# A change to a kernel

A Trainium2 kernel in Tile for eight cores. Each change is traced through the code before it is run; then its result is given, and at the end why.

## The inputs

From the reference program:

~~~python
kernel_name = 'mk_prb_d2_jaxref_r8_97765e'
~~~

The reference program's inputs, by name, type and shape, before any split over the cores:

~~~text
L0_attn_x: bfloat16 [4, 1024, 128]
L0_attn_wq: bfloat16 [128, 128]
L0_attn_aq: bfloat16 [16, 128]
L0_attn_bq: bfloat16 [128, 16]
L0_attn_wk: bfloat16 [128, 128]
L0_attn_ak: bfloat16 [16, 128]
L0_attn_bk: bfloat16 [128, 16]
L0_attn_wv: bfloat16 [128, 128]
L0_attn_av: bfloat16 [16, 128]
L0_attn_bv: bfloat16 [128, 16]
L0_attn_wo: bfloat16 [128, 128]
L0_attn_ao: bfloat16 [16, 128]
L0_attn_bo: bfloat16 [128, 16]
L0_ffn_Wr: bfloat16 [128, 8]
L0_ffn_W1: bfloat16 [8, 128, 512]
L0_ffn_W2: bfloat16 [8, 512, 128]
L0_ffn_W3: bfloat16 [8, 128, 512]
L1_attn_W: bfloat16 [768, 128]
L1_attn_b: bfloat16 [768]
L1_attn_Wd: bfloat16 [128, 256]
L1_ffn_gate_w: bfloat16 [128, 8]
L1_ffn_gate_b: bfloat16 [8]
L1_ffn_w1: bfloat16 [8, 128, 512]
L1_ffn_b1: bfloat16 [8, 512]
L1_ffn_w2: bfloat16 [8, 512, 128]
L1_ffn_b2: bfloat16 [8, 128]
~~~

## The kernel

This version passes the check below. Parts that the changes do not touch are left out, as marked.

~~~python
import concourse.bass as bass
from concourse import mybir
from concourse.masks import make_identity
AF = mybir.ActivationFunctionType
ALU = mybir.AluOpType
BF = mybir.dt.bfloat16
F32 = mybir.dt.float32
U32 = mybir.dt.uint32
AX = mybir.AxisListType
ET = mybir.EngineType
GROUPS = [
    [(0, 0, 512)],
# ... lines 13 to 19 left out
def kernel(tc, ins, outs):
    nc = tc.nc
    V, S, G, T = nc.vector, nc.scalar, nc.gpsimd, nc.tensor
    with tc.sbuf_pool(name="cst", bufs=1) as cst, tc.sbuf_pool(name="wk", bufs=2) as wk:
        _body(tc, nc, V, S, G, T, cst, wk, ins, outs)
def _body(tc, nc, V, S, G, T, cst, wk, ins, outs):
    ins = {k: v[tuple(slice(None) for _ in v.shape)] for k, v in ins.items()}
    def sb(name, shape, dt=F32):
        return cst.tile(list(shape), dt, name=name)
    ld = nc.sync.dma_start
# ... lines 30 to 34 left out
    W1 = sb("W1", [128, 8, 512], BF)
    W3 = sb("W3", [128, 8, 512], BF)
    W2 = sb("W2", [128, 8, 4, 128], BF)
    U1 = sb("U1", [128, 8, 512], BF)
    U2 = sb("U2", [128, 8, 4, 128], BF)
    x_src = ins["L0_attn_x"].rearrange("b (m h q c) d -> (b h) m q (c d)", h=2, q=16, c=4)
    for h in range(2):
        [nc.scalar, nc.sync][h].dma_start(out=x_all[:, 4 * h:4 * h + 4, :].rearrange("p c d -> p (c d)"), in_=x_src[h])
    def ld_w(i):
        n = "kqvo"[i]
# ... lines 45 to 61 stand in the diff
    wd = sb("wd", [128, 256], BF)
    ld(out=wd[:], in_=ins["L1_attn_Wd"])
    gb_b = sb("gb_b", [128, 8], BF)
    ld(out=gb_b[:], in_=ins["L1_ffn_gate_b"].unsqueeze(0).partition_broadcast(128).rearrange("p o e -> p (o e)"))
    b2_b = sb("b2_b", [16, 128], BF)
    for k in range(2):
        ld(out=b2_b[8 * k:8 * k + 8], in_=ins["L1_ffn_b2"])
    bg_b = sb("bg_b", [128, 6], BF)
# ... lines 70 to 76 stand in the diff
    make_identity(nc, id_f[:])
    id_b = sb("id_b", [128, 128], BF)
    G.tensor_copy(id_b[:], id_f[:])
    msk2 = sb("msk2", [128, 2, 64], BF)
    G.memset(msk2[:], 1.0)
    G.affine_select(out=msk2[:], in_=msk2[:], pattern=[[64, 2], [1, 64]], compare_op=ALU.is_ge, fill=0.0, base=0, channel_multiplier=-1)
# ... lines 83 to 87 left out
    kmask = sb("kmask", [128, 4])
    msk = sb("msk", [128, 1, 64], BF)
# ... lines 90 to 93 left out
        V.tensor_scalar(out=rs, in0=mv, scalar1=1e-5, scalar2=None, op0=ALU.add)
        S.activation(rs, rs, AF.Ln)
        S.activation(rs, rs, AF.Exp, scale=-0.5)
    def ln_apply(eng, out, x, m, r):
        eng.tensor_scalar(out=out, in0=x, scalar1=m, scalar2=r, op0=ALU.subtract, op1=ALU.mult)
    def router(lg, x32, wr, name, bias=None, eps=False, use_tanh=False):
        l = sb(name + "l", [128, 4, 8])
        if bias is None:
            V.tensor_copy(l[:], lg[:])
        else:
            V.tensor_tensor(out=l[:], in0=lg[:], in1=bias.unsqueeze(1).broadcast_to([128, 4, 8]), op=ALU.add)
        mx = sb(name + "mx", [128, 4, 8])
        ix = sb(name + "ix", [128, 4, 8], U32)
        for c in range(4):
            V.max(out=mx[:, c, :], in_=l[:, c, :])
        ex = sb(name + "ex", [128, 4, 8])
        V.tensor_tensor(out=ex[:], in0=mx[:], in1=mx[:, :, 0:1].broadcast_to([128, 4, 8]), op=ALU.subtract)
        for c in range(4):
            V.max_index(out=ix[:, c, :], in_max=mx[:, c, :], in_values=l[:, c, :])
        ixf = sb(name + "ixf", [128, 4, 2])
        V.tensor_copy(ixf[:], ix[:, :, 0:2])
        cb = sb(name + "cb", [128, 4, 8])
        cb2 = sb(name + "cb2", [128, 4, 8])
        io = iota8[:].unsqueeze(1).broadcast_to([128, 4, 8])
        for k, t in ((0, cb), (1, cb2)):
            V.tensor_tensor(out=t[:], in0=io, in1=ixf[:, :, k:k + 1].broadcast_to([128, 4, 8]), op=ALU.is_equal)
        yield
        if use_tanh:
            S.activation(ex[:], ex[:], AF.Tanh, scale=0.5)
        else:
            S.activation(ex[:], ex[:], AF.Exp)
        yield
        if use_tanh:
            om = sb(name + "om", [128, 4, 8])
            V.tensor_scalar(out=om[:], in0=ex[:], scalar1=-1.0, scalar2=1.0, op0=ALU.mult, op1=ALU.add)
            V.reciprocal(om[:], om[:])
            V.scalar_tensor_tensor(out=ex[:], in0=ex[:], scalar=1.0, in1=om[:], op0=ALU.add, op1=ALU.mult)
        den = sb(name + "den", [128, 4, 1])
        V.tensor_tensor(out=den[:], in0=ex[:, :, 0:1], in1=ex[:, :, 1:2], op=ALU.add)
        if eps:
            sm = sb(name + "sm", [128, 4, 1])
            V.reduce_sum(out=sm[:], in_=ex[:], axis=AX.X)
            V.scalar_tensor_tensor(out=den[:], in0=sm[:], scalar=1e-9, in1=den[:], op0=ALU.mult, op1=ALU.add)
        V.reciprocal(den[:], den[:])
        w = sb(name + "w", [128, 4, 2])
        V.tensor_tensor(out=w[:], in0=ex[:, :, 0:2], in1=den[:].broadcast_to([128, 4, 2]), op=ALU.mult)
        for k, t in ((0, cb), (1, cb2)):
            V.tensor_tensor(out=t[:], in0=t[:], in1=w[:, :, k:k + 1].broadcast_to([128, 4, 8]), op=ALU.mult)
        V.tensor_tensor(out=cb[:], in0=cb[:], in1=cb2[:], op=ALU.add)
        yield cb
    cbd = nc.dram_tensor("cbd", [8, 512], F32)
    with tc.manual_schedule(engines={ET.Activation, ET.PE, ET.DVE, ET.Pool, ET.SP}):
# ... lines 146 to 148 left out
        V.reduce_sum(out=kmask[:], in_=id_f[:].rearrange("p (i j d) -> p j i d", j=4, d=8), axis=AX.XY)
# ... lines 150 to 154 left out
        G.memset(perm[:], 0.0)
        for k in range(2):
            G.tensor_copy(perm[:, k, :].rearrange("p (i jj r) -> p i jj r", jj=2, r=16)[:, :, :, 0:8], id_b[:].rearrange("p (i k jj d) -> p k i jj d", k=2, jj=2, d=8)[:, k])
        V.reduce_sum(out=den01[:, 0:1], in_=id_f[:].rearrange("p (a t r) -> p t a r", t=2, r=8)[:, 1], axis=AX.XY)
        V.tensor_scalar(out=den01[:, 1:2], in0=den01[:, 0:1], scalar1=-1.0, scalar2=1.0, op0=ALU.mult, op1=ALU.add)
        for t in range(2):
            G.tensor_copy(dperm[:].rearrange("p (a t r) -> p t a r", t=2, r=8)[:, t], id_f[:].rearrange("p (a t r) -> p t a r", t=2, r=8)[:, 1])
# ... lines 162 to 172 stand in the diff
            def warm(n):
                for _ in range(n):
                    T.matmul(wmt[0][:, 0:128], lhsT=id_b[:], rhs=id_b[:], start=True, stop=True)
# ... lines 176 to 178 left out
            def fold_a(lo, hi, ev):
                bt = bank("bt", (16, 4, 128), BF)
                fold_t.append(bt)
                for i in range(lo, hi):
                    T.transpose(bt[:, i, :], b4[:, i, :], id_b[:])
                ev(bT[:, lo:hi], bt[:, lo:hi])
            def fold_b(lo, hi, ev):
                wt = bank("wt", (128, 4, 128))
                for i in range(lo, hi):
                    T.matmul(wt[:, i, :], lhsT=w4[:, i, :], rhs=id_b[:], start=True, stop=False)
                    T.matmul(wt[:, i, :], lhsT=a4[:, i, :], rhs=bT[:, i, :], start=False, stop=True)
                ev(WT[:, lo:hi], wt[:, lo:hi])
            def s_16th(o, i):
                S.activation(o, i, AF.Copy, scale=1.0 / 16)
            def v_16th(o, i):
# ... lines 194 to 202 left out
            for h in range(2):
                lo, hi = 4 * h, 4 * h + 4
# ... lines 205 to 208 left out
                ln_rs(mva[:, lo:hi, 1:2], rsa[:, lo:hi])
                if h == 0:
                    s_16th(bT[:, 0:2], fold_t[0][:, 0:2])
            V.scalar_tensor_tensor(out=nmr[:, 0:2], in0=mva[:, 0:2, 0:1], scalar=-1.0, in1=rsa[:, 0:2], op0=ALU.mult, op1=ALU.mult)
            for c in range(2):
                S.activation(xna[:, c, :], x_all[:, c, :], AF.Identity, bias=nmr[:, c, :], scale=rsa[:, c, :])
# ... lines 215 to 221 stand in the diff
                pta = bank("pta", (128, 4, 128), BF)
                for c in range(4):
                    T.transpose(pta[:, c, :], xna[:, 4 * h + c, :], id_b[:])
                V.tensor_copy(xaT[:, h, :].rearrange("d (p c) -> d c p", c=4), pta[:])
                warm(3)
            xo16 = sb("xo16", [128, 512], BF)
            KT = sb("KT", [128, 1024], BF)
            KTm = sb("KTm", [128, 4, 1024], BF)
            def kview(t, h):
                return t.rearrange("d (m h r) -> d m h r", h=2, r=64)[:, :, h, :]
            pks = []
            for h in range(2):
# ... lines 234 to 339 stand in the diff
            xn = sb("xn", [128, 4, 128])
            xo32 = sb("xo32", [128, 4, 128])
            wr = sb("wr", [128, 2, 8])
            WgT = sb("WgT", [128, 6, 128], BF)
            WdT = sb("WdT", [128, 2, 128], BF)
            Wo = sb("Wo", [128, 2, 128], BF)
            y_sb = sb("y_sb", [128, 4, 128])
            cns, st8 = [], {}
            def own():
                V.tensor_copy(x_own[:], x_all[:, bass.ds(4 * h_v, 4), :])
                V.tensor_copy(mvo[:], mva[:, bass.ds(4 * h_v, 4), 0:1])
                V.tensor_copy(rso[:], rsa[:, bass.ds(4 * h_v, 4), :])
# ... lines 352 to 359 stand in the diff
                    T.transpose(pt[:, c, :], xn[:, c, :], id_f[:])
                V.tensor_copy(xo32[:], pt[:])
            def values(n):
                pv = bank("pv", (128, 4, 128))
                for k in range(4):
                    kb = 4 * n + k
                    for h in range(2):
                        T.matmul(pv[64 * h:64 * h + 64, k, :], lhsT=xaT[:, h, 64 * kb:64 * kb + 64], rhs=WT[:, 2, :], start=True, stop=True)
                pvr = pv[:].rearrange("p k (i j d) -> p k i j d", j=4, d=8)
                for j in range(4):
                    o = 16 * (j % 2)
                    V.tensor_copy(vaug[:, 4 * n:4 * n + 4, j, :, o:o + 8], pvr[:, :, :, j, :])
            def ktm(j):
                V.tensor_scalar(out=KTm[:, j, :], in0=KT[:], scalar1=kmask[:, j:j + 1], scalar2=None, op0=ALU.mult)
            def logits0(lo, hi):
                if lo == 0:
                    st8["lg"] = bank("lgt", (128, 4, 8))
# ... lines 377 to 383 stand in the diff
                    ld(out=U1[:, e:e + 4], in_=ins["L1_ffn_w1"][e:e + 4].rearrange("e d f -> d e f"))
                    ld(out=U2[:, e:e + 4], in_=ins["L1_ffn_w2"][e:e + 4].rearrange("e (p b) d -> p e b d", b=4))
            def router_act():
                next(st8["r"])
            def router_end():
                st8["cb"] = next(st8["r"])
            def combine_bcast():
                cbT_p = bank("cbT_p", (8, 4, 128))
# ... lines 392 to 400 stand in the diff
                for k in range(6):
                    T.transpose(wgp[:, k, :], wg[:, k, :], id_b[:])
                V.tensor_copy(WgT[:], wgp[:])
            def l1_wd():
                wdp = bank("wdp", (128, 2, 128), BF)
                for k in range(2):
                    T.transpose(wdp[:, k, :], wd[:, 128 * k:128 * k + 128], id_b[:])
                V.tensor_scalar(out=WdT[:], in0=wdp[:], scalar1=0.5, scalar2=None, op0=ALU.mult)
            def out_weights():
# ... lines 410 to 413 left out
            def norm_a(k):
                dt_ = bank("dt_", (128, 4, 8))
                for c in range(4):
                    T.matmul(dt_[:, c, :], lhsT=cds[k][:, c::4], rhs=id_f[:, 8::16], start=True, stop=True)
                rd = wk.tile([128, 4, 8], F32, name="rd", tag="rd")
                V.reciprocal(rd[:], dt_[:])
                st8["rd%d" % k] = dt_
                rdx = wk.tile([128, 4, 8, 16], F32, name="rdx", tag="f32", bufs=3)
                V.tensor_copy(rdx[:], rd[:].unsqueeze(3).broadcast_to([128, 4, 8, 16]))
                st8["rdx%d" % k] = rdx
# ... lines 424 to 428 left out
            def check_a():
# ... lines 430 to 439 left out
            def check_c():
                st8["n_ok"] = nc.values_load(nok[:], min_val=0, max_val=8192)
            lnd, rbs, cnl = {}, {}, {}
            def last_ln(h):
                lnd[h] = wk.tile([128, 2, 128], F32, name="lnd", tag="f32", bufs=3)
                S.activation(lnd[h][:], cur["ctx"][:].rearrange("k (p c) -> k c p", c=4)[:, 2 * h:2 * h + 2], AF.Ln, scale=den01[:, 0:1], bias=den01[:, 1:2])
            def last_perm(h):
# ... lines 447 to 457 stand in the diff
                V.tensor_tensor(out=cnl[h][:], in0=cur["ctx"][:].rearrange("k (p c) -> k c p", c=4)[:, 2 * h:2 * h + 2], in1=rbs[h][:], op=ALU.mult)
            def norm_rb(k):
                st8["rb"] = rb = bank("rb")
                for c in range(4):
                    T.matmul(rb[:, 128 * c:128 * c + 128], lhsT=st8["rdx%d" % k][:, c].rearrange("p a r -> p (a r)"), rhs=id_f[:], start=True, stop=True)
            def norm_b(k):
                norm_rb(k)
                rb = st8["rb"]
                cn = sb("cn%d" % len(cns), [128, 4, 128], BF)
                V.tensor_tensor(out=cn[:], in0=cds[k][:].rearrange("k (p c) -> k c p", c=4), in1=rb[:].rearrange("k (c p) -> k c p", c=4), op=ALU.mult)
                cns.append(cn)
            def l1_consts():
                G.tensor_scalar(out=bgh[:], in0=bg_b[:], scalar1=0.5, scalar2=None, op0=ALU.mult)
                G.tensor_scalar(out=bgp[:], in0=bg_b[:], scalar1=0.5, scalar2=None, op0=ALU.add)
                G.tensor_copy(gbf[:], gb_b[:])
                G.tensor_copy(b1f[:], b1_b[:])
                G.memset(C[:], 1.0)
                G.memset(lnb[:], -11.512925464970229)
            lnb = sb("lnb", [128, 1])
            bgh = sb("bgh", [128, 6])
# ... lines 478 to 496 stand in the diff
                qt = sb("qt", [128, 4])
                V.tensor_copy(qt[:].unsqueeze(1), qt2[:, one(h_v, 1), :])
                kt = pt_([128, 1024], "kt")
# ... lines 500 to 506 stand in the diff
                mx = sb("mx", [128, 4, 4, 4])
# ... lines 508 to 515 stand in the diff
                    V.tensor_copy(Kc[:].unsqueeze(1), KTm[:, one(j, 1), :])
                    V.tensor_scalar(out=ma[:], in0=kt[:], scalar1=qt[:, one(qc, 1)], scalar2=-1e30, op0=ALU.is_gt, op1=ALU.mult)
                    for i in range(4):
                        for n in range(2):
                            sq = bank("sq")
                            T.matmul(sq[:], lhsT=Qc[32 * i:32 * i + 32, :], rhs=Kc[32 * i:32 * i + 32, 512 * n:512 * n + 512], start=True, stop=True)
                            V.tensor_tensor(out=ss[:, 512 * n:512 * n + 512], in0=sq[:], in1=ma[:, 512 * n:512 * n + 512], op=ALU.add)
                        V.reduce_max(out=mxf[:, one(qj, 1), i:i + 1], in_=ss[:].unsqueeze(1), axis=AX.X)
                pcs = sb("pcs", [128, 3, 4, 4, 4], BF)
                for t in range(3):
# ... lines 526 to 545 stand in the diff
                    for t in range(3):
                        V.tensor_copy(Z[:].rearrange("q c (i g d) -> q c g i d", g=4, d=8)[:, :, one(jn, 1), :, t], pcs[:, t, :, one(j, 1), :])
                    pz_ = bank("pz_")
                    for c in range(4):
                        T.matmul(pz_[:, 128 * c:128 * c + 128], lhsT=Z[:, c, :], rhs=id_b[:], start=True, stop=True)
                    V.scalar_tensor_tensor(out=q2[:], in0=QT[:], scalar=keep[:, one(jn, 1)], in1=pz_[:], op0=ALU.mult, op1=ALU.add)
                    V.tensor_scalar(out=k2[:].unsqueeze(1), in0=KTm[:, one(j, 1), :], scalar1=kmask[:, one(jn, 1)], scalar2=None, op0=ALU.add)
                    ctx = bankc("ectx")
                    T.matmul(ctx[:], lhsT=zz[:], rhs=QT[:], start=True, stop=False, skip_group_check=True)
                    with tc.For_i(0, 8) as kb:
# ... lines 556 to 558 left out
                        for i in range(4):
                            sc = bank("esc")
                            T.matmul(sc[:], lhsT=kk[32 * i:32 * i + 32, :], rhs=q2[32 * i:32 * i + 32, :], start=True, stop=True)
                            V.tensor_scalar(out=se[:], in0=sc[:], scalar1=0.0, scalar2=None, op0=ALU.min)
                            S.activation(P[:, i, :], se[:], AF.Exp, scale=1.0 / 8.0 ** 0.5)
                        V.tensor_tensor(out=P[:], in0=P[:], in1=mk[:].broadcast_to([128, 4, 512]), op=ALU.mult)
                        for i in range(4):
                            T.matmul(ctx[32 * i:32 * i + 32, :], lhsT=vv[:, i, :], rhs=P[:, i, :], start=False, stop=False, skip_group_check=True)
                    V.tensor_tensor(out=ecd[:, one(j // 2, 1), :], in0=ecd[:, one(j // 2, 1), :], in1=ctx[:].unsqueeze(1), op=ALU.add)
                for k in range(2):
# ... lines 569 to 672 stand in the diff
                V.tensor_scalar(out=rs1[:], in0=mv1[:, :, 1:2], scalar1=1e-5, scalar2=None, op0=ALU.add)
            def ln2_rs():
                S.activation(rs1[:], rs1[:], AF.Ln)
                S.activation(rs1[:], rs1[:], AF.Exp, scale=-0.5)
            def ln2_stats():
                for h in range(2):
                    ln2_copy(h)
# ... lines 680 to 707 stand in the diff
            tail_proj(1, 1, cnl[1], True)
            check_b()
            for h in range(2):
# ... lines 711 to 726 stand in the diff
            xp16 = sb("xp16", [128, 4, 128], BF)
            xp32 = sb("xp32", [128, 4, 128])
            V.tensor_copy(xp16[:, 0:2], pt1[0][:])
            S.copy(xp16[:, 2:4], pt1[1][:])
            for k in range(2):
                V.tensor_copy(xp32[:, 2 * k:2 * k + 2], pt1[k][:])
            xpl = xp16[:].rearrange("d c p -> d p c")
            xpc = xp16[:].rearrange("d c p -> d (c p)")
# ... lines 735 to 746 stand in the diff
                e, f = divmod(b, 4)
                if f == 0:
                    ys[e] = bank2("y", (128, 4, 128))
                y = ys[e]
                ac = accs.pop(b)
# ... lines 752 to 755 left out
            def l1_comb(e):
                y = ys[e]
                for c in range(4):
                    V.scalar_tensor_tensor(out=(ob if e == 7 else x1)[:, c, :], in0=y[:, c, :], scalar=l1["cb"][:, c, e:e + 1], in1=x1[:, c, :], op0=ALU.mult, op1=ALU.add)
            Ft = sb("Ft", [128, 2, 512])
            Ut = sb("Ut", [128, 2, 512])
            gts = [(g, k) for k in (2, 0, 1) for g in range(2)]
# ... lines 763 to 780 stand in the diff
                if k == 1:
                    V.scalar_tensor_tensor(out=Ut[:, g, :], in0=t[:], scalar=1.0, in1=sgs[g][:], op0=ALU.add, op1=ALU.mult)
# ... lines 783 to 793 left out
            def logits1(lo, hi):
                if lo == 0:
                    l1["lg"] = bank2("lg1", (128, 4, 8))
                for c in range(lo, hi):
                    T.matmul(l1["lg"][:, c, :], lhsT=xp32[:, c, :], rhs=wr[:, 1, :], start=True, stop=True)
            def route_a():
                l1["r"] = router(l1["lg"], xp32, wr[:, 1, :], "r1", bias=gbf[:], eps=True, use_tanh=True)
                next(l1["r"])
            def route_b():
                next(l1["r"])
# ... lines 804 to 810 stand in the diff
                while w:
                    o = pt_[:, :, :, 0:w] if w > 1 else ex[:, 1].unsqueeze(3)
                    G.tensor_tensor(out=o, in0=pt_[:, :, :, 0:w], in1=pt_[:, :, :, w:2 * w], op=ALU.mult)
                    w //= 2
            def scan(out, g):
                V.tensor_tensor_scan(out=out[:, g, :], data0=Ft[:, g, :], data1=Ut[:, g, :], initial=0.0, op0=ALU.mult, op1=ALU.add)
# ... lines 817 to 852 left out
            for n in range(6):
# ... lines 854 to 862 left out
                warm(4)
            route_b()
# ... lines 865 to 871 stand in the diff
                18: [lambda: scan(hb, 1)],
# ... lines 873 to 879 stand in the diff
                        (recv,) = cc.sems
                        cc.remote_dma_broadcast_einops(exg[:], ex[:].rearrange("p a g m -> p (a g m)"), remote_sem=recv, repeat="R p f -> S p R f")
# ... lines 882 to 890 left out
            with tc.collective(replica_groups=[list(range(8))], shared_outs=[og[:]], sems=1) as cc:
                (recv,) = cc.sems
                cc.remote_dma_broadcast_einops(og[:], ob[:].rearrange("p c d -> p (c d)"), remote_sem=recv, repeat="R p f -> S p R f")
# ... lines 894 to 898 left out
~~~

## The check

Each version is built for the chip and then run in the instruction-level simulator with its race detector on. The run must end, and the outputs must be finite and agree with the reference within bounds. A version can fail by a data race, a semaphore race, a deadlock, NaN or inf, wrong values, a read of memory that it has not written, or a refusal by the build. The simulator fills memory that was never written with NaN and refuses most reads of bytes that still belong to an earlier tile. Tile gives a tile its slot at its first write; tiles of one tag take their slots in the order in which the code first writes them, while other ready work may be reordered; a deadlock over slots is found when the kernel is built.

## Change 1, to the kernel above

~~~diff
--- before.py
+++ after.py
@@ -45,17 +45,18 @@
         ld(out=w4[:, i, :], in_=ins["L0_attn_w" + n])
         ld(out=b4[:, i, :], in_=ins["L0_attn_b" + n])
         ld(out=a4[:, i, :], in_=ins["L0_attn_a" + n])
-    def ld_w13(e, n):
-        ld(out=W1[:, e:e + n], in_=ins["L0_ffn_W1"][e:e + n].rearrange("e d f -> d e f"))
-        ld(out=W3[:, e:e + n], in_=ins["L0_ffn_W3"][e:e + n].rearrange("e d f -> d e f"))
+    def ld_e(W, n, lo, hi):
+        ld(out=W[:, lo:hi], in_=ins["L0_ffn_" + n][lo:hi].rearrange("e d f -> d e f"))
     ld_w(0)
     ld_w(1)
+    ld_e(W1, "W1", 0, 2)
     ld_w(2)
     ld(out=wr_b[:, 0, :], in_=ins["L0_ffn_Wr"])
-    ld_w13(0, 2)
+    ld_e(W1, "W1", 2, 4)
+    ld_e(W1, "W1", 4, 8)
     ld_w(3)
+    ld_e(W3, "W3", 0, 4)
     ld(out=W2[:, 0:4], in_=ins["L0_ffn_W2"][0:4].rearrange("e (p b) d -> p e b d", b=4))
-    ld_w13(2, 2)
     ld(out=wr_b[:, 1, :], in_=ins["L1_ffn_gate_w"])
     wg = sb("wg", [128, 6, 128], BF)
     ld(out=wg[:], in_=ins["L1_attn_W"].rearrange("(k p) d -> p k d", p=128))
@@ -70,7 +71,7 @@
     ld(out=bg_b[:], in_=ins["L1_attn_b"].rearrange("(k p) -> p k", p=128))
     b1_b = sb("b1_b", [128, 8, 4], BF)
     ld(out=b1_b[:], in_=ins["L1_ffn_b1"].rearrange("e (p b) -> p e b", b=4))
-    ld_w13(4, 4)
+    ld_e(W3, "W3", 4, 8)
     ld(out=W2[:, 4:8], in_=ins["L0_ffn_W2"][4:8].rearrange("e (p b) d -> p e b d", b=4))
     vaug = sb("vaug", [128, 8, 4, 4, 32], BF)
     id_f = sb("id_f", [128, 128])
@@ -162,11 +163,17 @@
         S.preload_act_table_set("natural_log_exp_and_others")
         with tc.psum_pool(name="ps", bufs=1) as ps:
             def bank(name, shape=(128, 512), dt=F32):
-                return ps.tile(list(shape), dt, name=name, tag="hg", bufs=3)
+                return ps.tile(list(shape), dt, name=name, tag="hg", bufs=2)
             p4 = tc.psum_pool(name="p4", bufs=1)
             p4t = p4.__enter__()
             def bank2(name, shape=(128, 512), dt=F32):
                 return p1t.tile(list(shape), dt, name=name, tag="y", bufs=4)
+            def banky(name, shape=(128, 512), dt=F32):
+                return ps.tile(list(shape), dt, name=name, tag="yy")
+            grot = [0]
+            def bankg(name):
+                grot[0] += 1
+                return (banky if grot[0] % 3 == 0 else bank)(name)
             def bankc(name, shape=(128, 512), dt=F32):
                 return ps.tile(list(shape), dt, name=name, tag="cy")
             wmt = [bankc("wm")]
@@ -215,7 +222,7 @@
             warm(3)
             fold_b(0, 2, S.copy)
             warm(14)
-            S.preload_act_table_set("exp_and_others")
+            S.preload_act_table_set("silu_and_others")
             for c in range(2, 8):
                 ln_apply(V, xna[:, c, :], x_all[:, c, :], mva[:, c, 0:1], rsa[:, c, :])
             for h in range(2):
@@ -234,106 +241,88 @@
                 pk = bank("pk")
                 T.matmul(pk[:], lhsT=WT[:, 0, :], rhs=xaT[:, h, :], start=True, stop=True)
                 pks.append(pk[:].rearrange("d (m r) -> d m r", r=64))
-            pq = bank("pq")
+            pq = banky("pq")
             T.matmul(pq[:].unsqueeze(1), lhsT=WT[:, 1, :], rhs=xaT[:, bass.ds(h_t, 1), :], start=True, stop=True)
             QT = sb("QT", [128, 512], BF)
-            V.tensor_scalar(out=kview(KTm[:, 0, :], 0), in0=pks[0], scalar1=kmask[:, 0:1], scalar2=None, op0=ALU.mult)
-            S.activation(kview(KTm[:, 0, :], 1), pks[1], AF.Copy, scale=kmask[:, 0:1])
-            V.tensor_copy(QT[:], pq[:])
-            V.tensor_copy(kview(KT[:], 0), pks[0])
-            V.tensor_copy(kview(KT[:], 1), pks[1])
             V.tensor_copy(xo16[:].unsqueeze(1), xaT[:, bass.ds(h_v, 1), :])
             xoc16 = sb("xoc16", [128, 4, 128], BF)
+            V.tensor_copy(xoc16[:], xo16[:].rearrange("d (p c) -> d c p", c=4))
             xoc = xoc16[:].rearrange("d c p -> d (c p)")
-            warm(6)
             steps = [(j, gi) for j in range(4) for gi in range(5)]
             NS = len(steps)
             sct, Pt, cur = {}, {}, {}
-            def score(s):
+            def bank_s(name):
+                return p4t.tile([128, 2, 512], F32, name=name, tag="sc", bufs=2)
+            def score(s, h):
                 j, gi = steps[s]
-                sc = p4t.tile([128, 4, 512], F32, name="scr", tag="sc")
+                sc = bank_s("scr")
                 for kb, off, n in GROUPS[gi]:
-                    for i in range(4):
-                        T.matmul(sc[:, i, off:off + n], lhsT=KTm[32 * i:32 * i + 32, j, 128 * kb:128 * kb + 128], rhs=QT[32 * i:32 * i + 32, 512 - n:512], start=True, stop=True)
-                sct[s] = sc
-            def expo(s):
+                    for k in range(2):
+                        i = 2 * h + k
+                        T.matmul(sc[:, k, off:off + n], lhsT=KTm[32 * i:32 * i + 32, j, 128 * kb:128 * kb + 128], rhs=QT[32 * i:32 * i + 32, 512 - n:512], start=True, stop=True)
+                sct[(s, h)] = sc
+            def expo(s, h):
                 j, gi = steps[s]
-                P = Pt[(j, gi)] = wk.tile([128, 4, 512], BF, name="P", tag="P", bufs=6)
+                if h == 0:
+                    Pt[(j, gi)] = wk.tile([128, 4, 512], BF, name="P", tag="P", bufs=5)
+                P = Pt[(j, gi)]
                 wid = GROUPS[gi][-1][1] + GROUPS[gi][-1][2]
-                S.activation(P[:, :, 0:wid], sct.pop(s)[:, :, 0:wid], AF.Exp, bias=-25.0, scale=1.0 / 8.0 ** 0.5)
-                eng = V if s == NS - 1 else G
-                for kb, off, n in GROUPS[gi]:
-                    eng.tensor_tensor(out=P[:, :, off:off + 64], in0=P[:, :, off:off + 64], in1=msk[:].broadcast_to([128, 4, 64]), op=ALU.mult)
-            cds = []
+                S.activation(P[:, 2 * h:2 * h + 2, 0:wid], sct.pop((s, h))[:, :, 0:wid], AF.Exp, bias=-25.0, scale=1.0 / 8.0 ** 0.5)
+                if h:
+                    eng = V if s == NS - 1 else G
+                    for kb, off, n in GROUPS[gi]:
+                        eng.tensor_tensor(out=P[:, :, off:off + 64], in0=P[:, :, off:off + 64], in1=msk[:].broadcast_to([128, 4, 64]), op=ALU.mult)
+            cds = [sb("cd%d" % k, [128, 512]) for k in range(2)]
             def pv_group(q):
                 j, gi = divmod(q, 5)
                 P = Pt.pop((j, gi))
-                first, last = gi == 0 and j != 1, gi == 4 and j != 0
+                first, last = gi == 0 and j % 2 == 0, gi == 4 and j % 2 == 1
                 if first:
                     cur["ctx"] = bankc("ctx")
                 ctx = cur["ctx"]
-                if first and j == 3:
-                    T.matmul(ctx[:], lhsT=id_f[:], rhs=cds[1][:], start=True, stop=False, skip_group_check=True)
-                    first = False
                 for kb, off, n in GROUPS[gi]:
                     for i in range(4):
                         T.matmul(ctx[32 * i:32 * i + 32, 512 - n:512], lhsT=vaug[:, kb, j, i, :], rhs=P[:, i, off:off + n], start=first, stop=last, skip_group_check=True)
-                if last and j < 3:
-                    cd = sb("cd%d" % (j // 2), [128, 512])
-                    V.tensor_copy(cd[:], ctx[:])
-                    cds.append(cd)
+                if last and j == 1:
+                    V.tensor_copy(cds[0][:], ctx[:])
             hts, acs, xcs, cBs = {}, {}, {}, {}
             def xc_load(e):
-                cBs[e] = wk.tile([128, 512], F32, name="cB", tag="cB", bufs=4)
+                cBs[e] = wk.tile([128, 512], F32, name="cB", tag="cB", bufs=2)
                 nc.sync.dma_start(out=cBs[e][:], in_=cbd[e:e + 1, :].partition_broadcast(128).rearrange("p o l -> p (o l)"))
             def xc(e):
                 xcs[e] = sb("xc%d" % e, [128, 512], BF)
                 G.tensor_tensor(out=xcs[e][:], in0=xo32[:].rearrange("d c p -> d (c p)"), in1=cBs.pop(e)[:], op=ALU.mult)
-                if e + 4 < 8:
-                    xc_load(e + 4)
-            def ffn_ph(b):
-                e, f = divmod(b, 4)
-                ph = bank("ph")
-                T.matmul(ph[:], lhsT=W1[:, e, f::4], rhs=xoc, start=True, stop=True)
-                hts[b] = ph
-            def ffn_t(b):
-                t = wk.tile([128, 512], F32, name="t", tag="f32", bufs=3)
-                S.activation(t[:], hts[b][:], AF.Tanh, scale=0.5)
-                hts[b] = (t, hts[b])
-            def ffn_u(b):
-                t, ph = hts[b]
-                u = wk.tile([128, 512], F32, name="u", tag="uu", bufs=8)
-                V.scalar_tensor_tensor(out=u[:], in0=t[:], scalar=1.0, in1=ph[:], op0=ALU.add, op1=ALU.mult)
-                hts[b] = u
+                if e + 2 < 8:
+                    xc_load(e + 2)
+            def ffn_h(p):
+                ph = bank_s("ph")
+                for k in range(2):
+                    e, f = divmod(2 * p + k, 4)
+                    T.matmul(ph[:, k, :], lhsT=W1[:, e, f::4], rhs=xoc, start=True, stop=True)
+                hts[p] = ph
+            def ffn_silu(p):
+                t = wk.tile([128, 2, 512], BF, name="si", tag="si", bufs=16)
+                S.activation(t[:], hts[p][:], AF.Silu)
+                hts[p] = t
             def ffn_pg(b):
                 e, f = divmod(b, 4)
                 pg = bank("pg")
                 T.matmul(pg[:], lhsT=W3[:, e, f::4], rhs=xcs[e][:], start=True, stop=True)
-                ac = wk.tile([128, 512], BF, name="ac", tag="ac", bufs=18)
-                V.tensor_tensor(out=ac[:], in0=hts.pop(b)[:], in1=pg[:], op=ALU.mult)
+                ac = wk.tile([128, 512], BF, name="ac", tag="ac", bufs=7)
+                V.tensor_tensor(out=ac[:], in0=hts[b // 2][:, b % 2, :], in1=pg[:], op=ALU.mult)
                 acs[b] = ac
-            def ffn_y(b, y, first):
+            yl = []
+            def ffn_x():
+                yl.append(banky("yl", (128, 4, 128)))
+                T.matmul(yl[0][:].rearrange("p c d -> p (c d)"), lhsT=id_b[:], rhs=x_own[:].rearrange("p c d -> p (c d)"), start=True, stop=False, skip_group_check=True)
+            def ffn_y(b):
                 e, f = divmod(b, 4)
                 ac = acs.pop(b)
                 for c in range(4):
-                    T.matmul(y[:, c, :], lhsT=ac[:, 128 * c:128 * c + 128], rhs=W2[:, e, f, :], start=first and c == 0, stop=False, skip_group_check=True)
-            yl = []
-            yhl = sb("yhl", [128, 2, 512], BF)
-            def tail_split():
-                ysf = y_sb[:].rearrange("p c d -> p (c d)")
-                G.tensor_copy(yhl[:, 0, :], ysf)
-                G.tensor_tensor(out=yhl[:, 1, :], in0=ysf, in1=yhl[:, 0, :], op=ALU.subtract)
-            def tail_start():
-                for h in range(2):
-                    for k in range(2):
-                        T.matmul(yl[h][:].rearrange("p c d -> p (c d)"), lhsT=id_b[:], rhs=yhl[:, k, 256 * h:256 * h + 256], start=k == 0, stop=False, skip_group_check=True)
-            def tail_y(b):
-                e, f = divmod(b, 4)
-                for c in range(4):
-                    T.matmul(yl[c // 2][:, c % 2, :], lhsT=acs[b][:, 128 * c:128 * c + 128], rhs=W2[:, e, f, :], start=False, stop=False, skip_group_check=True)
+                    T.matmul(yl[0][:, c, :], lhsT=ac[:, 128 * c:128 * c + 128], rhs=W2[:, e, f, :], start=False, stop=False, skip_group_check=True)
             def tail_proj(h, k, cn, last):
                 for c in range(2):
-                    T.matmul(yl[h][:, c, :], lhsT=cn[:, c, :], rhs=Wo[:, k, :], start=False, stop=last and c == 1, skip_group_check=True)
+                    T.matmul(yl[0][:, 2 * h + c, :], lhsT=cn[:, c, :], rhs=Wo[:, k, :], start=False, stop=last and h == 1 and c == 1, skip_group_check=True)
             x_own = sb("x_own", [128, 4, 128], BF)
             mvo = sb("mvo", [128, 4, 1])
             rso = sb("rso", [128, 4, 1])
@@ -352,8 +341,6 @@
                 V.tensor_copy(wr[:], wr_b[:])
                 for c in range(4):
                     ln_apply(V, xn[:, c, :], x_own[:, c, :], mvo[:, c, :], rso[:, c, :])
-            def own2():
-                V.tensor_copy(xoc16[:], xo16[:].rearrange("d (p c) -> d c p", c=4))
             def own_T():
                 pt = bank("pt", (128, 4, 128))
                 for c in range(4):
@@ -377,7 +364,7 @@
                 for c in range(lo, hi):
                     T.matmul(st8["lg"][:, c, :], lhsT=xo32[:, c, :], rhs=wr[:, 0, :], start=True, stop=True)
                 if hi == 4:
-                    st8["r"] = router(st8["lg"], xo32, wr[:, 0, :], "r0")
+                    st8["r"] = router(st8["lg"], xo32, wr[:, 0, :], "r0", use_tanh=True)
                     next(st8["r"])
             def load_u():
                 for e in range(0, 8, 4):
@@ -392,9 +379,9 @@
                 for c in range(4):
                     T.transpose(cbT_p[:, c, :], st8["cb"][:, c, :], id_f[:])
                 cbT0 = sb("cbT0", [8, 4, 128])
-                V.tensor_scalar(out=cbT0[:], in0=cbT_p[:], scalar1=0.5, scalar2=None, op0=ALU.mult)
+                V.tensor_copy(cbT0[:], cbT_p[:])
                 nc.sync.dma_start(out=cbd[:, :], in_=cbT0[:].rearrange("e c p -> e (c p)"))
-                for e in range(4):
+                for e in range(2):
                     xc_load(e)
             def l1_wg():
                 wgp = bank("wgp", (128, 6, 128), BF)
@@ -447,11 +434,11 @@
                 rbs[h] = bank2("rbp", (128, 256))
                 T.matmul(rbs[h][:], lhsT=dperm[:], rhs=lnd[h][:].rearrange("k c p -> k (c p)"), start=True, stop=True)
             def last_exp(h):
-                r = wk.tile([128, 2, 128], F32, name="rbe", tag="uu", bufs=8)
+                r = wk.tile([128, 2, 128], F32, name="rbe", tag="uu", bufs=4)
                 S.activation(r[:].rearrange("k c p -> k (c p)"), rbs[h][:], AF.Exp, scale=-1.0, accum_out=big[:, h:h + 1])
                 rbs[h] = r
             def last_chk(h):
-                j = wk.tile([128, 2, 128], F32, name="chk", tag="cB", bufs=4)
+                j = wk.tile([128, 2, 128], F32, name="chk", tag="cB", bufs=2)
                 S.activation(j[:], lnd[h][:], AF.Exp, bias=lnb[:], accum_out=big[:, 2 + h:3 + h])
             def last_cn(h):
                 cnl[h] = sb("cnl%d" % h, [128, 2, 128], BF)
@@ -478,19 +465,10 @@
             bgp = sb("bgp", [128, 6])
             gbf = sb("gbf", [128, 8])
             b1f = sb("b1f", [128, 8, 4])
-            fill = {
-                2: [combine_bcast, lambda: fold_b(3, 4, V.tensor_copy), lambda: values(0), lambda: values(1), lambda: ktm(1)],
-                3: [lambda: ktm(2)],
-                4: [out_weights],
-                8: [load_u, lambda: ktm(3)],
-                10: [l1_consts],
-                14: [lambda: norm_a(0), check_a],
-                15: [lambda: norm_b(0)],
-            }
             def exact_attention():
                 one = bass.ds
                 def pt_(shape, name):
-                    return wk.tile(list(shape), F32, name=name, tag="P", bufs=6)
+                    return wk.tile(list(shape), F32, name=name, tag="P", bufs=5)
                 qt2 = sb("qt2", [128, 2, 4])
                 G.iota(qt2[:], pattern=[[64, 2], [256, 4]], base=0, channel_multiplier=1, allow_small_or_imprecise_dtypes=True)
                 G.tensor_scalar(out=qt2[64:128], in0=qt2[64:128], scalar1=64.0, scalar2=None, op0=ALU.add)
@@ -500,7 +478,7 @@
                 G.iota(kt[:], pattern=[[1, 1024]], base=0, channel_multiplier=0, allow_small_or_imprecise_dtypes=True)
                 qk2 = pt_([128, 2, 512], "qk2")
                 G.iota(qk2[:], pattern=[[64, 2], [128, 8], [1, 64]], base=0, channel_multiplier=-1, allow_small_or_imprecise_dtypes=True)
-                qk = wk.tile([128, 512], F32, name="qk", tag="cB", bufs=4)
+                qk = wk.tile([128, 512], F32, name="qk", tag="cB", bufs=2)
                 V.tensor_copy(qk[:].unsqueeze(1), qk2[:, one(h_v, 1), :])
                 kb128 = sb("kb128", [128, 8])
                 V.tensor_scalar(out=kb128[:], in0=iota8[:], scalar1=128.0, scalar2=None, op0=ALU.mult)
@@ -508,8 +486,8 @@
                 mxf = mx[:].rearrange("q c j i -> q (c j) i")
                 ma = pt_([128, 1024], "ma")
                 ss = pt_([128, 1024], "ss")
-                Qc = wk.tile([128, 128], BF, name="Qc", tag="ac", bufs=18)
-                Kc = wk.tile([128, 1024], BF, name="Kc", tag="uu", bufs=8)
+                Qc = wk.tile([128, 128], BF, name="Qc", tag="ac", bufs=7)
+                Kc = wk.tile([128, 1024], BF, name="Kc", tag="uu", bufs=4)
                 with tc.For_i(0, 16) as qj:
                     qc, j = qj // 4, qj % 4
                     V.tensor_copy(Qc[:], QT[:, one(qc * 128, 128)])
@@ -526,20 +504,20 @@
                     V.tensor_scalar(out=pcs[:, t], in0=mx[:], scalar1=-1.0, scalar2=None, op0=ALU.mult)
                     if t < 2:
                         V.tensor_tensor(out=mx[:], in0=mx[:], in1=pcs[:, t], op=ALU.add)
-                zz = wk.tile([128, 128], BF, name="zz", tag="ac", bufs=18)
+                zz = wk.tile([128, 128], BF, name="zz", tag="ac", bufs=7)
                 V.memset(zz[:], 0.0)
-                Z = wk.tile([128, 4, 128], BF, name="Z", tag="ac", bufs=18)
-                q2 = wk.tile([128, 512], BF, name="q2", tag="ac", bufs=18)
-                k2 = wk.tile([128, 1024], BF, name="k2", tag="uu", bufs=8)
+                Z = wk.tile([128, 4, 128], BF, name="Z", tag="ac", bufs=7)
+                q2 = wk.tile([128, 512], BF, name="q2", tag="ac", bufs=7)
+                k2 = wk.tile([128, 1024], BF, name="k2", tag="uu", bufs=4)
                 ecd = pt_([128, 2, 512], "ecd")
                 V.memset(ecd[:], 0.0)
-                kk = wk.tile([128, 128], BF, name="kk", tag="ac", bufs=18)
-                vv = wk.tile([128, 4, 32], BF, name="vv", tag="ac", bufs=18)
+                kk = wk.tile([128, 128], BF, name="kk", tag="ac", bufs=7)
+                vv = wk.tile([128, 4, 32], BF, name="vv", tag="ac", bufs=7)
                 keep = sb("keep", [128, 4])
                 V.tensor_scalar(out=keep[:], in0=kmask[:], scalar1=-1.0, scalar2=1.0, op0=ALU.mult, op1=ALU.add)
-                P = wk.tile([128, 4, 512], BF, name="P", tag="P", bufs=6)
+                P = wk.tile([128, 4, 512], BF, name="P", tag="P", bufs=5)
                 se = wk.tile([128, 512], F32, name="se", tag="f32", bufs=3)
-                mk = wk.tile([128, 1, 512], BF, name="mk", tag="ac", bufs=18)
+                mk = wk.tile([128, 1, 512], BF, name="mk", tag="ac", bufs=7)
                 with tc.For_i(0, 4) as j:
                     jn = (j + 1) % 4
                     V.memset(Z[:], 0.0)
@@ -569,104 +547,96 @@
                     V.tensor_copy(cds[k][:], ecd[:, k, :])
                     norm_a(k)
                     norm_b(k)
-                tail_start()
-                for b in range(first_y, 32):
-                    tail_y(b)
+                yo = bank("yo", (128, 4, 128))
                 for k in range(2):
-                    for h in range(2):
-                        tail_proj(h, k, cns[1 + k][:, 2 * h:2 * h + 2, :], k == 1)
+                    for c in range(4):
+                        T.matmul(yo[:, c, :], lhsT=cns[1 + k][:, c, :], rhs=Wo[:, k, :], start=k == 0 and c == 0, stop=k == 1 and c == 3, skip_group_check=True)
+                V.tensor_tensor(out=yl[0][:], in0=yo[:], in1=y_sb[:], op=ALU.add)
                 ln2_stats()
-            TN = {s: 2 for s in range(3, 19)}
-            PG = {s: 2 for s in range(5, 20)}
-            PV = {4: [0, 1], 5: [2, 3], 6: [4, 5], 13: [10, 11], 14: [12, 13], 15: [14], 19: [15, 16, 17, 18]}
-            PV.update({q + 1: [q] for q in range(6, 10)})
-            WIN = ((11, 12, 3), (16, 17, 3))
-            XC = {s: s - 4 for s in range(4, 12)}
-            nb, ng, ny, win = 0, 0, 0, None
+            ng, ny = 0, 0
             def pg(n):
                 nonlocal ng
                 for _ in range(n):
-                    if ng < nu:
+                    if ng < 32:
                         ffn_pg(ng)
                         ng += 1
-            def window(s, half):
-                nonlocal win, first_y, ny
-                for n, (lo, hi, k) in enumerate(WIN):
-                    if s == lo and half == 0:
-                        win = bankc("yw", (128, 4, 128))
-                        first_y = ny
-                    if lo <= s <= hi:
-                        for _ in range(k):
-                            if ny < ng:
-                                ffn_y(ny, win, ny == first_y)
-                                ny += 1
-                    if s == hi and half == 1:
-                        V.tensor_tensor(out=y_sb[:], in0=y_sb[:] if n else x_own[:], in1=win[:], op=ALU.add)
-                if s == NS - 1 and half == 0:
-                    tail_split()
-            first_y = 0
-            score(0)
-            own()
-            fold_a(2, 3, v_16th)
-            nu = 0
+            def ys_(n, lag=1):
+                nonlocal ny
+                for _ in range(n):
+                    if ny < ng - lag:
+                        ffn_y(ny)
+                        ny += 1
+            def keys():
+                V.tensor_copy(QT[:], pq[:])
+                V.tensor_copy(kview(KT[:], 0), pks[0])
+                V.tensor_copy(kview(KT[:], 1), pks[1])
+            def v_copy(o, i):
+                V.tensor_copy(o, i)
+            fill0 = {
+                1: [keys, lambda: fold_a(2, 3, v_16th)],
+                2: [own, ffn_x],
+                3: [lambda: fold_b(2, 3, v_copy)],
+                4: [own_T],
+                6: [lambda: logits0(0, 4)],
+                7: [lambda: values(0), router_act],
+                8: [router_end, combine_bcast],
+                9: [lambda: values(1)],
+                10: [lambda: ktm(0)],
+                11: [lambda: fold_a(3, 4, v_16th), lambda: ktm(1)],
+                12: [lambda: fold_b(3, 4, v_copy), l1_wg],
+                13: [out_weights, l1_wd, lambda: ktm(2)],
+                14: [l1_consts, lambda: ktm(3), lambda: xc(0)],
+                15: [lambda: xc(1), load_u],
+            }
+            ffn_h(0)
+            ffn_h(1)
+            for p in range(16):
+                ffn_silu(p)
+                if p + 2 < 16:
+                    ffn_h(p + 2)
+                else:
+                    score(0, p - 14)
+                for f in fill0.get(p, []):
+                    f()
+            S.preload_act_table_set("exp_and_others")
+            fill1 = {
+                13: [lambda: norm_a(0), check_a],
+                14: [lambda: norm_b(0)],
+            }
+            XC = {0: 2, 2: 3, 4: 4, 6: 5, 8: 6, 10: 7}
             for s in range(NS):
-                if s == 2:
-                    router_act()
-                expo(s)
-                if s < 2:
-                    warm(12)
-                    if s:
-                        logits0(0, 4)
-                    score(s + 1)
-                    if s == 0:
-                        fold_b(2, 3, V.tensor_copy)
-                        own_T()
-                    else:
-                        own2()
-                    continue
-                if s == 2:
-                    router_end()
-                    fold_a(3, 4, v_16th)
-                    l1_wg()
-                    l1_wd()
-                tn, gn = TN.get(s, 0), PG.get(s, 0)
-                pg(1 if gn else 0)
-                if tn:
-                    ffn_ph(nb)
-                for q in PV.get(s, []):
-                    pv_group(q)
-                if tn > 1:
-                    ffn_ph(nb + 1)
+                expo(s, 0)
+                if s + 1 < NS:
+                    score(s + 1, 0)
+                pg(1)
+                if s > 1:
+                    pv_group(s - 2)
+                expo(s, 1)
+                if s + 1 < NS:
+                    score(s + 1, 1)
+                pg(1)
+                ys_(2)
                 if s in XC:
                     xc(XC[s])
-                window(s, 0)
-                for i in range(tn):
-                    ffn_t(nb + i)
-                if s + 1 < NS:
-                    score(s + 1)
-                for i in range(tn):
-                    ffn_u(nb + i)
-                for f in fill.get(s, []):
+                for f in fill1.get(s, []):
                     f()
-                pg(gn - 1)
-                window(s, 1)
-                nb += tn
-                nu = nb
+                if s == NS - 2:
+                    ys_(32, 0)
+                    V.tensor_copy(y_sb[:], yl[0][:])
+            pv_group(18)
             p4.__exit__(None, None, None)
             p1 = tc.psum_pool(name="p1", bufs=1)
             p1t = p1.__enter__()
-            first_y = ny
             x1 = sb("x1", [128, 4, 128])
             st1 = sb("st1", [128, 4, 6])
             mv1 = sb("mv1", [128, 4, 2])
             rs1 = sb("rs1", [128, 4, 1])
             xn1 = sb("xn1", [128, 4, 128])
-            yl += [bank2("yl", (128, 2, 128)) for _ in range(2)]
             def ln2_copy(h):
-                S.copy(x1[:, 2 * h:2 * h + 2, :], yl[h][:])
+                S.copy(x1[:, 2 * h:2 * h + 2, :], yl[0][:, 2 * h:2 * h + 2, :])
             def ln2_bn(h):
                 for c in range(2):
-                    V.bn_stats(out=st1[:, 2 * h + c, :], in_=yl[h][:, c, :])
+                    V.bn_stats(out=st1[:, 2 * h + c, :], in_=yl[0][:, 2 * h + c, :])
             def ln2_var():
                 for c in range(4):
                     V.bn_aggr(out=mv1[:, c, :], in_=st1[:, c, :])
@@ -680,28 +650,20 @@
                     ln2_bn(h)
                 ln2_var()
                 ln2_rs()
-            def ys_(k):
-                nonlocal ny
-                for _ in range(k):
-                    if ny < ng:
-                        tail_y(ny)
-                        ny += 1
             S.preload_act_table_set("natural_log_exp_and_others")
             pv_group(19)
             last_ln(0)
             last_ln(1)
             last_chk(0)
-            tail_start()
-            pg(1)
+            for h in range(2):
+                tail_proj(h, 0, cns[0][:, 2 * h:2 * h + 2, :], False)
             last_perm(0)
-            pg(1)
             last_perm(1)
             last_exp(0)
             last_exp(1)
             last_chk(1)
-            for h in range(2):
-                tail_proj(h, 0, cns[0][:, 2 * h:2 * h + 2, :], False)
-            ys_(32)
+            wmt[0] = bank("wm0")
+            warm(8)
             last_cn(0)
             tail_proj(0, 1, cnl[0], True)
             last_cn(1)
@@ -711,16 +673,18 @@
                 ln2_bn(h)
                 ln2_copy(h)
             ln2_var()
+            wmt[0] = bankc("wm1")
+            warm(16)
             check_c()
             ln2_rs()
-            with tc.If(st8["n_ok"] < 4736):
+            with tc.If(st8["n_ok"] < 4608):
                 exact_attention()
             S.preload_act_table_set("gelu_and_others")
-            wmt[0] = bankc("wm1")
-            warm(44)
+            wmt[0] = bankc("wm2")
+            warm(14)
             pt1 = [bank("pt1", (128, 2, 128)) for _ in range(2)]
             for c in range(4):
-                ln_apply(G if c // 2 else V, xn1[:, c, :], (x1[:, c, :] if c // 2 else yl[0][:, c, :]), mv1[:, c, 0:1], rs1[:, c, :])
+                ln_apply(G if c == 3 else V, xn1[:, c, :], (x1[:, c, :] if c == 3 else yl[0][:, c, :]), mv1[:, c, 0:1], rs1[:, c, :])
             for c in range(4):
                 T.transpose(pt1[c // 2][:, c % 2, :], xn1[:, c, :], id_f[:])
             warm(6)
@@ -735,12 +699,12 @@
             phs, accs, ys = {}, {}, {}
             def l1_ph(b):
                 e, f = divmod(b, 4)
-                ph = bank("ph")
+                ph = bankg("ph")
                 T.matmul(ph[:], lhsT=U1[:, e, f::4], rhs=xpc, start=True, stop=True)
                 phs[b] = ph
             def l1_act(b):
                 e, f = divmod(b, 4)
-                ac = wk.tile([128, 512], BF, name="ac", tag="ac", bufs=18)
+                ac = wk.tile([128, 512], BF, name="ac", tag="ac", bufs=7)
                 S.activation(ac[:], phs.pop(b)[:], AF.Gelu, bias=b1f[:, e, f:f + 1])
                 accs[b] = ac
             def l1_y(b):
@@ -763,18 +727,18 @@
             zt, sgs = {}, {}
             def gate_mm(n):
                 g, k = gts[n]
-                z = bank("z")
+                z = bankg("z")
                 T.matmul(z[:], lhsT=WgT[:, 2 * k + g, :], rhs=xpl, start=True, stop=True)
                 zt[n] = z
             def gate_act(n):
                 g, k = gts[n]
-                t = wk.tile([128, 512], F32, name="t", tag="uu" if k == 1 else "f32", bufs=8 if k == 1 else 3)
+                t = wk.tile([128, 512], F32, name="t", tag="uu" if k == 1 else "f32", bufs=4 if k == 1 else 3)
                 S.activation(t[:], zt[n][:], AF.Tanh, bias=bgh[:, 2 * k + g:2 * k + g + 1], scale=0.5)
                 zt[n] = (zt[n], t)
                 if k == 0:
                     G.tensor_scalar(out=Ft[:, g, :], in0=t[:], scalar1=0.5, scalar2=0.5, op0=ALU.mult, op1=ALU.add)
                 if k == 2:
-                    sg = wk.tile([128, 512], F32, name="sg", tag="uu", bufs=8)
+                    sg = wk.tile([128, 512], F32, name="sg", tag="cB", bufs=2)
                     G.tensor_scalar(out=sg[:], in0=t[:], scalar1=0.5, scalar2=0.5, op0=ALU.mult, op1=ALU.add)
                     V.scalar_tensor_tensor(out=sg[:], in0=zt[n][0][:], scalar=bgp[:, 4 + g:5 + g], in1=sg[:], op0=ALU.add, op1=ALU.max)
                     sgs[g] = sg
@@ -804,7 +768,7 @@
                 l1["cb"] = next(l1["r"])
             def prods():
                 G.tensor_copy(Fs[:], Ft[:, :, 0::64])
-                pt_ = wk.tile([128, 2, 8, 32], F32, name="prd", tag="uu", bufs=8)
+                pt_ = wk.tile([128, 2, 8, 32], F32, name="prd", tag="uu", bufs=4)
                 G.tensor_tensor(out=pt_[:], in0=Fr[:, :, :, 0:32], in1=Fr[:, :, :, 32:64], op=ALU.mult)
                 G.memset(Ft[:, :, 0::64], 0.0)
                 w = 16
@@ -865,7 +829,7 @@
             local(0)
             comb_T()
             local(1)
-            fill1 = {
+            fill2 = {
                 7: [comb_T2, lambda: l1_comb(0)],
                 15: [carries],
                 16: [lambda: scan(hb, 0)],
@@ -873,7 +837,7 @@
             }
             for b in range(32):
                 l1_act(b)
-                for f in fill1.get(b, []):
+                for f in fill2.get(b, []):
                     f()
                 if b == 1:
                     with tc.collective(replica_groups=[list(range(8))], shared_outs=[exg[:]], sems=1) as cc:
~~~

### Trace

1. Hunks in order.
 - Loads: `ld_w13` becomes `ld_e`; W1 in 0:2, 2:4, 4:8, W3 in 0:4, 4:8.
 - PSUM: "hg" goes from 3 to 2, new "yy" (one buffer), "sc" becomes two tiles of two banks, `bankg` rotates.
 - Table set: `silu_and_others` replaces the first exp preload.
 - Attention and FFN: half scores, `ffn_h`/`ffn_silu` with tag "si" (16), `ffn_x`, `ffn_y` into one `yl`, `pv_group` without the reseed. `own2` is gone.
 - Router 0 uses tanh; `cbT0` is unscaled; two `xc_load` calls instead of four.
 - Smaller rings: P 5, ac 7, uu 4, cB 2.
 - New `fill0`/`fill1` schedule; exact path adds `yo` and `y_sb`; threshold 4608; new warm banks `wm0` to `wm2`.
 - Layer 1: `sg` moves to cB, `ph` and `z` use `bankg`, `fill1` becomes `fill2`.

2. Weight loads. W1 0:2, 2:4, 4:8 and W3 0:4, 4:8 cover all eight experts; W2 keeps 0:4 and 4:8. `ffn_pg(0)` reads W3 long after its load. Every byte has a writer.

3. PSUM total. hg 2 + yy 1 + cy 1 = 4 banks. "sc" is [128,2,512] fp32 = 4096 B, two banks, times 2 = 4. The sum is 8. After `p4.__exit__`, "y" takes 4 banks. It fits exactly.

4. Is a third hg tile needed at the start? The two `pk` tiles hold both slots, and `pq` is in yy. `keys` at p=1 reads pq and both pks, and `fold_a(2, 3, v_16th)` requests the next hg bank only after that. The intervening `ffn_h(0..3)` calls use "sc". No cycle there. Lines 194 to 208, which also use banks, are left out.

5. sc ring. `ffn_h(0)`, `ffn_h(1)` fill both slots; `ffn_silu(0)` frees one before `ffn_h(2)`. At p=14, silu(14) frees the slot for `score(0,0)`; at p=15 the same for `score(0,1)`. In the score loop `expo(s,0)` precedes `score(s+1,0)`, and likewise for half 1. The last trip s=19 issues no score. Closed.

6. Does a score read an unwritten KTm? The direct writes of KTm[:,0] are gone, but `ktm(0)` at p=10 writes it from KT, filled by `keys` at p=1. `ktm(1..3)` come at p=11, 13, 14. `score(0,0)` at p=14 needs only j=0. Closed.

7. FFN order. `xc(0)`, `xc(1)` run at p=14 and 15. Expert e is used from s=2e: e=2 at s=4, written at s=0; e=7 at s=14, written at s=10. cB has two slots, and `xc_load(e+2)` follows the multiply that frees one. Closed.

8. ac ring. Two `pg` per step make ng=2s+2, and `ys_(2)` brings ny to 2s+1, so at most three ac tiles wait against 7. At s=15, ng=32 and ny=31; at s=18 `ys_(32, 0)` emits the last one before `V.tensor_copy(y_sb[:], yl[0][:])`. Every product is in y_sb. Closed.

9. Accumulation. `ffn_x` writes all 512 columns with `start=True`; all later writes to yl have `start=False`. By the Trainium skill's PSUM page the zero region is the bank times the written quadrants, so one seed serves the bank, and a synchronised read mid-group is allowed. yl takes the yy slot after V reads pq at p=1, while `ffn_x` is at p=2. Closed as to bank state.

10. ctx. For j=0, gi=0 `first` is true; j=1 accumulates with `last` at q=9, copied to cds[0] at s=11. q=10 restarts at s=12 and q=19 ends the pair. The removed identity reload of cds[1] is replaced by continuous accumulation. P holds at most three tiles at once, against 5. `norm_a(0)` at s=13 follows the copy.

11. Math of SiLU. Before: (1+tanh(x/2))·x with a 0.5 on the combine weights. Now `AF.Silu` with `V.tensor_copy(cbT0[:], cbT_p[:])`. Equal. Router tanh: (1+t)/(1−t)=exp(x), and x ≤ 0 keeps the denominator at or above 1. Whether Tanh sits in the silu set is not stated by the Trainium skill; a load would be placed before it if not.

12. Operand types in the new matmul: `T.matmul(yl[0][:]..., lhsT=id_b[:], rhs=x_own[:]...)`. `id_b` is BF. `x_own = sb("x_own", [128, 4, 128], BF)` is BF as well. Would a bf16 stationary operand with an fp32 moving operand be legal? Other printed matmuls with visible dtypes match: `id_f` with `cds`, `xo32` with `wr` (fp32); `id_b` with `Z`, `cn` with `Wo` (bf16). The removed `tail_start` fed `id_b` only with `yhl`, a BF high/low split of an fp32 tile. The fp32 path differs in kind: explicit weight loading is not for fp32, since the matmul loads such weights itself. This pair does not mix the two paths. The Trainium skill does not state the mixing rule, but this pair does not need it.

13. Exact path rings. The P tag holds kt, qk2, ma, ss, ecd, P, six over five slots; kt, qk2, ma and ss are done before P, so a slot is free. The ac tag holds Qc, zz, Z, q2, kk, vv, mk = 7 of 7. uu holds Kc and k2. `yo` fits hg after `norm_b`. Closed.

14. Tail. `wm0` is in hg; `wm1` in cy waits for `last_cn(1)` to finish with ctx, which V does without needing T's later work. `G if c == 3` reads x1 in SBUF, so GpSimd touches no PSUM. `bankg` reaches yy after the V reads of yl. The gate loop's issue order is left out. sg uses two cB slots for two groups. Closed as printed.

15. Space. "si" adds 16·2048 = 32768 B. P saves 4096, uu 8192, ac 11264, cB 4096, yhl 2048, in all 29696; router `om` adds 128. Net growth is about 3200 B. The total cannot be formed, because tile declarations are left out.

16. The 4608 threshold only chooses between two paths that both compute the output; the counting lines are left out.

17. Weighing. Slots, order, counts and accumulation hold on the printed lines. No new operand on the printed lines is without support; what stays open is the total of step 15, met while the kernel is being built and on every schedule. A pass would need that total to fit; the forecast leans to a refusal by the build, with real doubt.

Verdict before the run: the build refuses it (chance of passing: 45 in 100).

### Result

The version passed the check.

## Why change 1 passed

A near version deadlocked:

~~~text
concourse.bass_interp.DeadlockException: Deadlock detected!
Tile ctx_640 (needed by I-641, InstMatmult from kernel.py::285) is waiting for a slot of tag 'cy' of pool 'ps' (bufs=1); all of that tag's slots are held by wm_197.
Tile cB_740 (needed by I-741, InstDMACopy from kernel.py::291) is waiting for a slot of tag 'cB' (without tag= or offset=, a tile's tag is its name) of pool 'wk' (bufs=2); all of that tag's slots are held by cB_596, cB_667.
If the tiles on a line above must be live at the same time, raise bufs= for their tag or give some of them another tag.
[cut]
~~~

From that version to this one:

~~~diff
--- before.py
+++ after.py
@@ -663,4 +663,5 @@
             last_exp(1)
             last_chk(1)
+            wmt[0] = bank("wm0")
             warm(8)
             last_cn(0)
~~~

The weakest place is the one-buffer tag "cy". `wmt = [bankc("wm")]` takes its only slot at the early warm-up matmuls. Later `cur["ctx"] = bankc("ctx")` needs that slot in `pv_group(0)`, at s=2. The slot is free only if no later matmul still writes the early tile. The line that ensures this is `wmt[0] = bank("wm0")` before `warm(8)`: from there the warm-up goes to an "hg" tile.

The near version lacks only that line, so `warm(8)` in the tail still writes wm_197. The tensor engine's order is the code's order under `tc.manual_schedule`; it stops at I-641, while the matmuls that would end wm_197's life stand behind it. The message names this: ctx_640 waits for 'cy', held by wm_197.

The cB line is likely a consequence: `score(3, 1)` stands behind the stalled matmul, so Pool's mask for s=3, and `xc(4)` behind it, never run, and cB_740 gets no slot.

The deciding rule comes from the message and the code: a slot is held until its tile's last access in program order. `wm1` and `wm2` follow the last reader of `ctx`, and `ectx` stands between them, after `warm(16)` and before `wm2`.

The trace in hindsight. Step 12 met `lhsT=id_b[:], rhs=x_own[:]`, and step 17 went wrong in its forecast of refusal. Step 12's remark that the matmul loads fp32 weights itself concerns fp32 stationary operands; here the stationary `id_b` is bf16, and so is the moving `x_own`. The build accepted this bf16 pair, and the check passed; nothing shown here was run on a chip.

Step 14 noted "`wm0` is in hg" but not why that line is needed. No step listed, for each "cy" tile in the printed lines, its first write and last access: wm, ctx for each pair of j, wm1, ectx, wm2. The printed `wmt = [bankc("wm")]`, `warm` writing `wmt[0]`, and `bufs=1` on `ps` show that list, and that the early tile must not be touched in the tail. Steps 5, 7, 8, 10 and 15 recount correctly.

To carry over. When a change adds a use of a helper that writes a held tile, such as `warm`, find which tile it names at that point: on a one-buffer tag, a late write keeps the slot and blocks every tile of that tag written in between.
